# A change to a kernel

A Trainium2 kernel in Tile for eight cores. Each change is traced through the code before it is run; then its result is given, and at the end why.

## The inputs

From the reference program:

~~~python
kernel_name = 'mk_xattn_ffn_d1_seqx_r2_6a3d5d'
~~~

The reference program's inputs, by name, type and shape, before any split over the cores:

~~~text
x: bfloat16 [2, 2048, 512]
ctx_1024: bfloat16 [2, 128, 512]
L0_xattn_Wq: bfloat16 [512, 512]
L0_xattn_Wk: bfloat16 [512, 512]
L0_xattn_Wv: bfloat16 [512, 512]
L0_xattn_Wo: bfloat16 [512, 512]
L0_xattn_gq: bfloat16 [32]
L0_xattn_bq: bfloat16 [32]
L0_xattn_gk: bfloat16 [32]
L0_xattn_bk: bfloat16 [32]
L0_ffn_Win: bfloat16 [512, 64]
L0_ffn_bin_: bfloat16 [64]
L0_ffn_W1: bfloat16 [64, 16]
L0_ffn_b1: bfloat16 [64, 16]
L0_ffn_W2: bfloat16 [64, 16]
L0_ffn_b2: bfloat16 [64]
L0_ffn_Wout: bfloat16 [64, 512]
L0_ffn_bout: bfloat16 [512]
~~~

## The kernel

This version passes the check below.

~~~python
import concourse.bass as bass
import concourse.tile as tile
from concourse import mybir
from concourse.libnrt import PhysicalAddress
from concourse.replica_groups import get_dma_mask_from_physical, logical_to_physical_core_id
BF = mybir.dt.bfloat16
F32 = mybir.dt.float32
ACT = mybir.ActivationFunctionType
ALU = mybir.AluOpType
AX = mybir.AxisListType
ENG = mybir.EngineType
D = 512
H = 16
HD = 32
KV = 128
M = 64
NT = 4
EPS = 1e-5
SCALE = 1.0 / float(HD) ** 0.5
BOUND = 30.0
ORDER = (
    "cT n10 consts cTe na0 k rl0 rx0 ke n11 na1 rl1 n30 rx1 kc ksq n31 xT0 xTe0 kv n12 kln gp kex fl xT1 q0 "
    "gpp n13 kn g4 qh0 na2 na3 xTe1 gc q1 rl2 rx2 qe0 tm kb gb c0 vv qe1 tme sq0 cb ec c1 nm2 vve fpp n32 vb "
    "v0 xT2 sq1 kt fpe fpw v1 xTe2 kte ln0 ex0 n33 xT3 sd ln1 q2 qn0 s0b s0a flp cs ex1 xTe3 qe2 flx wt c2 cse "
    "qn1 e0a wte q3 ww vx sq2 v2 qe3 av0a e0b r0a ln2 wwe s1b s1a sa0 av0b sa1 e1a o0a sae0 sa2 ex2 c3 r0b wwb "
    "sae1 qn2 o0b sq3 av1a sae2 oT0 wi1 r1a o1a wi0 v3 oTe0 e1b sg0 s2b s2a ln3 sc0 av1b fpc r1b e2b wo0 o1b "
    "oT1 fpool bn0 av2b r2b e2a oTe1 ba0 ex3 rsl0 av2a o2b x2e0 wo1 r2a qn3 o2a sg1 rsx0 sb0 st0 oT2 bn1 ba1 "
    "ste0 oTe2 s3b rsl1 x2e1 s3a wi2 h0 sc1 wo2 hh0 rsx1 e3b sg2 e3a sb1 bn2 st1 ste1 g0 av3b sc2 ba2 gT0 av3a "
    "x2e2 h1 r3b fi0a rsl2 r3a f0a fi0b o3b y0a rsx2 sb2 f0b wi3 o3a hh1 y0b oT3 st2 ste2 h2 g1 oTe3 hh2 wo3 "
    "bn3 fi1a gT1 f1a fi1b f1b ba3 y1a y1b rsl3 sa3 sg3 sae3 sc3 g2 rsx3 sb3 fi2a st3 x2e3 gT2 f2a ste3 fi2b "
    "f2b fi3b y2a h3 hh3 fi3a g3 y2b gT3 f3b f3a y3a y3b"
).split()
GROUPS = {"near": (1, 2, 3), "far": (4, 5, 6, 7)}
PIECES = [n for n in ORDER if n[0] == "y"]
ON_ACT = frozenset((
    "cTe ke xTe0 xTe1 qe1 oTe1 sb0 ste0 oTe2 x2e1 gT0 x2e2 y0a sb2 y0b oTe3 gT1 y1a y1b gT2 ste3 y2a y2b gT3 "
    "y3a"
).split())
ON_POOL = frozenset((
    "n32 n33 qn1 qn2 qn3"
).split())
ON_F32 = frozenset((
    "xTe3"
).split())
HALVED = ""
POST = "oT oTe wi wo bn x2e ba rsl rsx sg sc sb st ste h hh g gT fi f y".split()
HEAT = {"": 9, "cT": 5, "k": 4}
def swapped(r):
    return (r & 1) | ((r & 2) << 1) | ((r & 4) >> 1)
def input_shard_spec():
    return {
        "x": ("core_b", ("core_a", "hbm"), None),
        "ctx_1024": ("core_b", None, None),
        "L0_xattn_Wk": (None, ("core_a", "hbm")),
        "L0_xattn_Wv": (None, ("core_a", "hbm")),
    }
def kernel(tc, ins, outs):
    nc = tc.nc
    out = outs[0]
    x = ins["x"]
    ctx = ins["ctx_1024"]
    xt_view = x[:, :, :].rearrange("b (p t) d -> p (b t) d", t=NT)
    out_view = out[:, :, :].rearrange("b (r p t) d -> p (b r) t d", t=NT, p=128)
    from contextlib import ExitStack
    with ExitStack() as es:
        const = es.enter_context(tc.tile_pool(name="const", bufs=1))
        work = es.enter_context(tc.tile_pool(name="work", bufs=NT))
        ps_s = es.enter_context(tc.tile_pool(name="ps_s", bufs=2, space=bass.MemoryType.PSUM))
        ps = es.enter_context(tc.tile_pool(name="ps", bufs=4, space=bass.MemoryType.PSUM))
        recvs = [const.tile([128, 8, NT, D], BF, name=f"recv{i}") for i in range(2)]
        ysends = [const.tile([128, NT, D], BF, name=f"ysend{i}") for i in range(2)]
        knall = const.tile([128, 8, 128], BF, name="knall")
        vall = const.tile([128, 8, 128], BF, name="vall")
        wwall = const.tile([128, 8, M], BF, name="wwall")
        cc = es.enter_context(tc.collective(replica_groups=[list(range(8))],
                                         shared_outs=[r[:] for r in recvs] + [knall[:], vall[:], wwall[:]],
                                         sems=2 * len(PIECES) + 4))
        nc.scalar.preload_act_table_set("natural_log_exp_and_others")
        x_sb = const.tile([128, NT, D], BF, name="x_sb")
        c_sb = const.tile([128, D], BF, name="c_sb")
        wk = const.tile([128, 4, 128], BF, name="wk")
        wq = const.tile([128, 4, D], BF, name="wq")
        wv = const.tile([128, 4, 128], BF, name="wv")
        wo = const.tile([128, 4, D], BF, name="wo")
        win = const.tile([128, 4, M], BF, name="win")
        wout = const.tile([M + 1, D], BF, name="wout")
        gv = const.tile([HD, 3], BF, name="gv")
        fp = const.tile([M, 50], BF, name="fp")
        def wview(n):
            return ins[n][:, :].rearrange("(k p) n -> p k n", p=128)
        nc.sync.dma_start(x_sb[:, 0], xt_view[:, 0])
        nc.sync.dma_start(c_sb[:], ctx[0, :, :])
        nc.sync.dma_start(wk[:], ins["L0_xattn_Wk"][:, :].rearrange("(p k) n -> p k n", k=4))
        nc.sync.dma_start(x_sb[:, 1], xt_view[:, 1])
        for h in range(2):
            nc.sync.dma_start(wq[:, :, h * 256:(h + 1) * 256], wview("L0_xattn_Wq")[:, :, h * 256:(h + 1) * 256])
        nc.sync.dma_start(x_sb[:, 2], xt_view[:, 2])
        nc.sync.dma_start(x_sb[:, 3], xt_view[:, 3])
        for i, n in enumerate(("gq", "gk", "bq")):
            nc.sync.dma_start(gv[:, i:i + 1], ins["L0_xattn_" + n][:].unsqueeze(1))
        nc.sync.dma_start(wv[:], ins["L0_xattn_Wv"][:, :].rearrange("(p k) n -> p k n", k=4))
        ident = const.tile([128, 128], BF, name="ident")
        blk = const.tile([128, 4, HD], BF, name="blk")
        dup = const.tile([M, 2, M], BF, name="dup")
        eye2 = const.tile([128, M], BF, name="eye2")
        mean = const.tile([128, 128], BF, name="mean")
        epst = const.tile([128, 1], F32, name="epst")
        gT4 = const.tile([M + 1, NT, 128], BF, name="gT4")
        zeros = const.tile([128, 128], BF, name="zeros")
        nc.vector.memset(zeros[:], 0.0)
        nc.vector.memset(epst[:], EPS)
        nc.vector.memset(blk[:], 1.0 / HD)
        nc.vector.memset(mean[:], 1.0 / D)
        nc.vector.memset(gT4[M:M + 1, :, :], 1.0)
        with tc.manual_schedule(engines={ENG.Pool}):
            nc.gpsimd.memset(ident[:], 1.0)
            nc.gpsimd.affine_select(out=ident[:], in_=ident[:], pattern=[[-1, 128]], compare_op=ALU.is_equal,
                                    fill=0.0, base=0, channel_multiplier=1)
            nc.gpsimd.affine_select(out=blk[:], in_=blk[:], pattern=[[-HD, 4], [0, HD]], compare_op=ALU.is_ge,
                                    fill=0.0, base=0, channel_multiplier=1)
            nc.gpsimd.affine_select(out=blk[:], in_=blk[:], pattern=[[HD, 4], [0, HD]], compare_op=ALU.is_ge,
                                    fill=0.0, base=HD - 1, channel_multiplier=-1)
            nc.gpsimd.dma_start(fp[:, 0:16], ins["L0_ffn_W1"][:, :])
            nc.gpsimd.dma_start(fp[:, 16:32], ins["L0_ffn_b1"][:, :])
            nc.gpsimd.dma_start(fp[:, 32:48], ins["L0_ffn_W2"][:, :])
            nc.gpsimd.dma_start(fp[:, 48:49], ins["L0_ffn_bin_"][:].unsqueeze(1))
            nc.gpsimd.dma_start(fp[:, 49:50], ins["L0_ffn_b2"][:].unsqueeze(1))
            nc.gpsimd.tensor_copy(dup[:], ident[0:M, 0:M].unsqueeze(1).to_broadcast([M, 2, M]))
            nc.gpsimd.tensor_tensor(eye2[:], ident[:, 0:M], ident[:, M:2 * M], ALU.add)
        blk2 = blk[:].rearrange("p a b -> p (a b)")
        cen = const.tile([128, 128], BF, name="cen")
        one = const.tile([HD, 1], BF, name="one")
        nc.vector.memset(one[:], 1.0)
        warm = ps_s.tile([128, 2, 4, 128], F32, name="warm", tag="s")
        def heat(n):
            for _ in range(n):
                nc.tensor.matmul(warm[:, 0, 0, :], zeros[:], zeros[:],
                                 start=True, stop=True)
        rep = const.tile([HD, 4, HD], BF, name="rep")
        gp = const.tile([HD, 2], BF, name="gp")
        gsq = const.tile([HD, 2], F32, name="gsq")
        gfl = const.tile([HD, 2], BF, name="gfl")
        flag = const.tile([1, 1], mybir.dt.int32, name="flag")
        g4 = const.tile([128, 2], F32, name="g4")
        gc = const.tile([128, 128], BF, name="gc")
        tmat = const.tile([128, 128], BF, name="tmat")
        gbsel = const.tile([128, 4], BF, name="gbsel")
        cT = const.tile([128, 4, 128], BF, name="cT")
        kT = const.tile([128, 128], BF, name="kT")
        kn = const.tile([128, 128], BF, name="kn")
        vloc = const.tile([128, 128], BF, name="vloc")
        kt = const.tile([128, 4, 128], BF, name="kt")
        ec = const.tile([128, H], F32, name="ec")
        vx = const.tile([128, H, HD + 1], BF, name="vx")
        pf = const.tile([128, 25], F32, name="pf")
        bb = const.tile([128, 8], F32, name="bb")
        w1e = const.tile([128, 8, 128], BF, name="w1e")
        nb1e = const.tile([128, 8, 128], BF, name="nb1e")
        w2sel = const.tile([128, 8, 128], BF, name="w2sel")
        nc.vector.memset(w2sel[:], 0.0)
        wb = const.tile([M, 16], F32, name="wb")
        gcon = const.tile([M, 1], F32, name="gcon")
        winc = const.tile([128, 4, M], BF, name="winc")
        mv1 = const.tile([128, NT, 2], F32, name="mv1")
        rs1 = const.tile([128, NT, 1], F32, name="rs1")
        nm1 = const.tile([128, NT, 1], F32, name="nm1")
        sd1 = const.tile([128, NT, 1], F32, name="sd1")
        wchT = const.tile([128, 4, 128], BF, name="wchT")
        wwl = const.tile([128, M], BF, name="wwl")
        out_set = [0]
        P = {}
        S = {}
        def psum(n, shape, dt=F32):
            P[n] = ps.tile(shape, dt, name="p_" + n, tag="m")
            return P[n]
        def sbuf(n, t, shape, dt=BF):
            S[n + t] = work.tile(shape, dt, name=n)
            return S[n + t]
        def evac(n, dst, src):
            if n in ON_ACT:
                nc.scalar.copy(dst, src)
            else:
                nc.vector.tensor_copy(dst, src)
        def transposes(n, en, src, ks):
            mm = en in ON_ACT or en in ON_F32
            p = psum(n, [128, len(ks), 128], F32 if mm else BF)
            for z, k in enumerate(ks):
                blk_k = src[:, k, :] if n == "cT" else src[:, k * 128:(k + 1) * 128]
                if mm:
                    nc.tensor.matmul(p[:, z, :], blk_k, ident[:], start=True, stop=True)
                else:
                    nc.tensor.transpose(p[:, z, :], blk_k, ident[:])
        def proj_T(n, w, rhsT, dts):
            if n not in P:
                psum(n, [128, 4, 128])
            for dt in dts:
                for k in range(4):
                    nc.tensor.matmul(P[n][:, dt, :], w[:, k, dt * 128:(dt + 1) * 128], rhsT[:, k, :],
                                     start=(k == 0), stop=(k == 3))
        def rsqrt_eps(dst, tmp, var):
            nc.scalar.activation(tmp, var, ACT.Ln, bias=epst[0:var.shape[0], 0:1])
            nc.scalar.activation(dst, tmp, ACT.Exp, scale=-0.5)
        def consts():
            nc.vector.tensor_tensor(cen[:], ident[:], blk2, ALU.subtract)
            nc.vector.tensor_copy(rep[:], ident[0:HD, 0:HD].unsqueeze(1).to_broadcast([HD, 4, HD]))
        def gp_():
            nc.vector.tensor_tensor(gp[:, 0:1], gv[:, 0:1], gv[:, 1:2], ALU.mult)
            nc.vector.tensor_tensor(gp[:, 1:2], gv[:, 2:3], gv[:, 1:2], ALU.mult)
        def fl():
            nc.gpsimd.tensor_tensor(gsq[:], gp[:], gp[:], ALU.mult)
            nc.gpsimd.tensor_scalar(gfl[:], gsq[:], BOUND * BOUND / HD, None, ALU.is_gt)
        def flp():
            p = psum("flp", [1, 1])
            for z in range(2):
                nc.tensor.matmul(p[:], one[:], gfl[:, z:z + 1], start=(z == 0), stop=(z == 1))
        def flx():
            nc.vector.tensor_copy(flag[:], P["flp"][:])
        def gpp():
            nc.tensor.matmul(psum("gpp", [128, 2])[:], rep[:].rearrange("p a b -> p (a b)"), gp[:],
                             start=True, stop=True)
        def g4_():
            nc.vector.tensor_copy(g4[:], P["gpp"][:])
        def gc_():
            nc.vector.tensor_scalar(gc[:], cen[:], g4[:, 0:1], None, ALU.mult)
        def gb_():
            nc.vector.tensor_scalar(gbsel[:], blk[:, :, 0], g4[:, 1:2], float(HD), ALU.mult, ALU.mult)
        def tm():
            nc.tensor.matmul(psum("tm", [128, 128])[:], cen[:], gc[:], start=True, stop=True)
        def tme():
            nc.vector.tensor_copy(tmat[:], P["tm"][:])
        def cT_():
            transposes("cT", "cTe", c_sb[:].rearrange("s (p k) -> s k p", k=4), range(4))
        def cTe():
            evac("cTe", cT[:], P["cT"][:])
        def k_():
            p = psum("k", [128, 128])
            for k in range(4):
                nc.tensor.matmul(p[:], wk[:, k, :], cT[:, k, :], start=(k == 0), stop=(k == 3))
        def ke():
            evac("ke", kT[:], P["k"][:])
        def kc():
            nc.tensor.matmul(psum("kc", [128, 128])[:], cen[:], kT[:], start=True, stop=True)
        def ksq():
            nc.scalar.activation(sbuf("sq", "k", [128, 128])[:], P["kc"][:], ACT.Square)
        def kv():
            nc.tensor.matmul(psum("kv", [128, 128])[:], blk2, S["sqk"][:], start=True, stop=True)
        def kln():
            nc.scalar.activation(sbuf("lnv", "k", [128, 128], F32)[:], P["kv"][:], ACT.Ln, bias=epst[:, 0:1])
        def kex():
            nc.scalar.activation(sbuf("rr", "k", [128, 128])[:], S["lnvk"][:], ACT.Exp, scale=-0.5)
        def kn_():
            nc.vector.tensor_tensor(kn[:], P["kc"][:], S["rrk"][:], ALU.mult)
        def share(dst, src, sem):
            inc = cc.remote_dma_broadcast_einops(dst[:], src[:], remote_sem=sem, repeat="R p f -> S p R f")
            cc.wait_inc(sem, inc, acquire=[dst[:]])
        def kb():
            share(knall, kn, cc.sems[2 * len(PIECES) + 1])
            nc.gpsimd.memset(wo[0:1, 0, 0:1], 0.0)
            nc.sync.dma_start(wo[:], wview("L0_xattn_Wo"))
            nc.sync.dma_start(win[:], wview("L0_ffn_Win"))
            nc.sync.dma_start(wout[0:M, :], ins["L0_ffn_Wout"][:, :])
            nc.sync.dma_start(wout[M:M + 1, :], ins["L0_ffn_bout"][:].unsqueeze(0))
        def vb():
            share(vall, vloc, cc.sems[2 * len(PIECES) + 2])
        def kt_():
            nc.tensor.matmul(psum("kt", [128, 2, 2, 128])[:], tmat[:],
                             knall[:].rearrange("p (a r) k -> p a r k", a=2)[:, :, bass.ds(b_pe * 2, 2), :],
                             start=True, stop=True)
        def kte():
            evac("kte", kt[:].rearrange("p (a r) k -> p a r k", a=2), P["kt"][:])
        def cb():
            p = psum("cb", [128, H])
            for dt in range(4):
                nc.tensor.matmul(p[:, dt * 4:dt * 4 + 4], knall[:, bass.ds(b_pe * 2 + dt // 2 * 4 + dt % 2, 1), :].squeeze(1), gbsel[:],
                                 start=True, stop=True)
        def ec_():
            nc.scalar.activation(ec[:], P["cb"][:], ACT.Exp, scale=SCALE)
        def vv():
            p = psum("vv", [128, 128])
            for k in range(4):
                nc.tensor.matmul(p[:], cT[:, k, :], wv[:, k, :], start=(k == 0), stop=(k == 3))
        def vve():
            evac("vve", vloc[:], P["vv"][:])
        def vbatch():
            v_ = vall[:].rearrange("p (a r) (h d) -> p a (r h) d", a=2, d=HD)[:, :, bass.ds(b_dve * 8, 8), :]
            return vx[:].rearrange("p (a j) d -> p a j d", a=2)[:, :, :, 0:HD], v_
        def vx_():
            dst, v_ = vbatch()
            nc.vector.tensor_tensor(dst, v_, ec[:].rearrange("p (a j) -> p a j", a=2).unsqueeze(3).to_broadcast([128, 2, 8, HD]),
                                    ALU.mult)
            nc.vector.tensor_copy(vx[:, :, HD:HD + 1], ec[:].unsqueeze(2))
        def fpp():
            nc.tensor.matmul(psum("fpp", [128, 50])[:], dup[:].rearrange("p a b -> p (a b)"), fp[:],
                             start=True, stop=True)
        def fpe():
            p = P["fpp"]
            nc.vector.tensor_copy(pf[:, 24:25], p[:, 48:49])
            for jj in range(2):
                sl = slice(jj * M, (jj + 1) * M)
                nc.vector.tensor_copy(pf[sl, 0:24].rearrange("p (i j) -> p i j", i=3),
                                      p[sl, 0:48].rearrange("p (i j) -> p i j", i=3)[:, :, jj * 8:jj * 8 + 8])
        def fpw():
            nc.vector.scalar_tensor_tensor(bb[:], pf[:, 0:8], pf[:, 24:25], pf[:, 8:16], ALU.mult, ALU.add)
        def fpc():
            nc.vector.scalar_tensor_tensor(wb[:], fp[:, 0:16], pf[0:M, 24:25], fp[:, 16:32], ALU.mult, ALU.add)
            nc.vector.tensor_tensor(wb[:], wb[:], fp[:, 32:48], ALU.mult)
            nc.vector.tensor_reduce(gcon[:], wb[:], AX.X, ALU.add)
            nc.vector.tensor_tensor(gcon[:], gcon[:], fp[:, 49:50], ALU.add)
        def fpool():
            nc.gpsimd.tensor_copy(w1e[:], pf[:, 0:8].unsqueeze(2).to_broadcast([128, 8, 128]))
            nc.gpsimd.tensor_scalar(nb1e[:], bb[:].unsqueeze(2).to_broadcast([128, 8, 128]), -1.0, 0.0,
                                    ALU.mult, ALU.add)
            nc.gpsimd.tensor_tensor(w2sel[:, :, 0:M], eye2[:].unsqueeze(1).to_broadcast([128, 8, M]),
                                    pf[:, 16:24].unsqueeze(2).to_broadcast([128, 8, M]), ALU.mult)
        def cs_():
            p = psum("cs", [128, M])
            for k in range(4):
                nc.tensor.matmul(p[:], mean[:], win[:, k, :], start=(k == 0), stop=(k == 3))
        def cse():
            nc.vector.tensor_tensor(winc[:], win[:], P["cs"][:].unsqueeze(1).to_broadcast([128, 4, M]), ALU.subtract)
        def wt():
            transposes("wt", "wte", wo[:, bass.ds(pid_pe % 4, 1), :].squeeze(1), range(4))
        def wte():
            evac("wte", wchT[:], P["wt"][:])
        def ww():
            p = psum("ww", [128, M])
            for k in range(4):
                nc.tensor.matmul(p[:], wchT[:, k, :], winc[:, k, :], start=(k == 0), stop=(k == 3))
        def wwe():
            evac("wwe", wwl[:], P["ww"][:])
        def wwb():
            share(wwall, wwl, cc.sems[2 * len(PIECES) + 3])
        def sd():
            nc.gpsimd.tensor_scalar(sd1[:], mv1[:, :, 1:2], EPS, 0.0, ALU.add, ALU.add)
            nc.gpsimd.tensor_tensor(sd1[:], sd1[:], rs1[:], ALU.mult)
        def n1(t, i):
            nc.vector.bn_stats(sbuf("l1st", t, [128, 6], F32)[:], x_sb[:, i, :])
        def na(t, i):
            nc.vector.bn_aggr(mv1[:, i, :], S["l1st" + t][:])
        def rl(t, i):
            j = slice(i, NT if i == 2 else i + 1)
            nc.scalar.activation(rs1[:, j, :], mv1[:, j, 1:2], ACT.Ln, bias=epst[:, 0:1])
        def rx(t, i):
            j = slice(i, NT if i == 2 else i + 1)
            nc.scalar.activation(rs1[:, j, :], rs1[:, j, :], ACT.Exp, scale=-0.5)
        def nm(t, i):
            nc.gpsimd.tensor_tensor(nm1[:, 2:NT, :], mv1[:, 2:NT, 0:1], rs1[:, 2:NT, :], ALU.mult)
            nc.gpsimd.tensor_scalar(nm1[:, 2:NT, :], nm1[:, 2:NT, :], -1.0, 0.0, ALU.mult, ALU.add)
        def n3(t, i):
            xh = sbuf("xh", t, [128, D])
            if "n3" + t in ON_POOL:
                nc.gpsimd.tensor_scalar(xh[:], x_sb[:, i, :], rs1[:, i, :], nm1[:, i, :], ALU.mult, ALU.add)
            else:
                nc.vector.tensor_scalar(xh[:], x_sb[:, i, :], mv1[:, i, 0:1], rs1[:, i, :], ALU.subtract, ALU.mult)
        def xT(t, i):
            transposes("xT" + t, "xTe" + t, S["xh" + t], range(4))
        def xTe(t, i):
            evac("xTe" + t, sbuf("xT", t, [128, 4, 128])[:], P["xT" + t][:])
        def q(t, i):
            proj_T("q" + t, wq, S["xT" + t], range(2 if t == "0" else 4))
        def qh(t, i):
            proj_T("q" + t, wq, S["xT" + t], range(2, 4))
        def qe(t, i):
            evac("qe" + t, sbuf("qT", t, [128, 4, 128])[:], P["q" + t][:])
        def c(t, i):
            nc.tensor.matmul(psum("c" + t, [128, 4, 128])[:], cen[:], S["qT" + t][:], start=True, stop=True)
        def sq(t, i):
            nc.scalar.activation(sbuf("sq", t, [128, 4, 128])[:], P["c" + t][:], ACT.Square)
        def v(t, i):
            nc.tensor.matmul(psum("v" + t, [128, 4, 128])[:], blk2, S["sq" + t][:], start=True, stop=True)
        def ln(t, i):
            nc.scalar.activation(sbuf("lnv", t, [128, 4, 128], F32)[:], P["v" + t][:], ACT.Ln, bias=epst[:, 0:1])
        def ex(t, i):
            nc.scalar.activation(sbuf("rr", t, [128, 4, 128])[:], S["lnv" + t][:], ACT.Exp, scale=-0.5)
        def qn(t, i):
            e_ = nc.gpsimd if "qn" + t in ON_POOL else nc.vector
            e_.tensor_tensor(sbuf("qn", t, [128, 4, 128])[:], S["qT" + t][:], S["rr" + t][:], ALU.mult)
        def s(t, i, h):
            if h == "b":
                return
            ps4 = [ps_s.tile([128, 2, 4, 128], F32, name="p_s", tag="s") for _ in "ab"]
            P["s" + t + "a"], P["s" + t + "b"] = ps4
            for dt in range(4):
                for r in range(4):
                    nc.tensor.matmul(ps4[r // 2][:, r % 2, dt, :], kt[r * HD:(r + 1) * HD, dt, :],
                                     S["qn" + t][r * HD:(r + 1) * HD, dt, :], start=True, stop=True)
        def e(t, i, h):
            nc.scalar.activation(sbuf("pr" + h, t, [128, 2, 4, 128])[:], P["s" + t + h][:], ACT.Exp, scale=SCALE)
        def av(t, i, h):
            p = psum("av" + t + h, [128, 2, 4, HD + 1])
            for rr in range(2):
                r = "ab".index(h) * 2 + rr
                for dt in range(4):
                    nc.tensor.matmul(p[:, rr, dt, :], S["pr" + h + t][:, rr, dt, :], vx[:, dt * 4 + r, :],
                                     start=True, stop=True)
        def r(t, i, h):
            nc.vector.reciprocal(sbuf("rd" + h, t, [128, 2, 4, 1], F32)[:], P["av" + t + h][:, :, :, HD:HD + 1])
        def o(t, i, h):
            if "o" + t not in S:
                sbuf("o", t, [128, H, HD])
            ov = S["o" + t][:].rearrange("p (a r) d -> p r a d", r=4)
            r0 = "ab".index(h) * 2
            nc.vector.tensor_tensor(ov[:, r0:r0 + 2], P["av" + t + h][:, :, :, 0:HD],
                                    S["rd" + h + t][:].to_broadcast([128, 2, 4, HD]), ALU.mult)
        def half(h, n):
            return range(n) if h is None else range("ab".index(h) * n // 2, ("ab".index(h) + 1) * n // 2)
        def halved(t):
            return t in HALVED and not out_set[0]
        def cols(h):
            return slice(half(h, D)[0], half(h, D)[-1] + 1)
        def oT(t, i, h=None):
            n = t + (h or "")
            transposes("oT" + n, "oTe" + n, S["o" + t][:].rearrange("p h d -> p (h d)"), half(h, 4))
        def oTe(t, i, h=None):
            n = t + (h or "")
            evac("oTe" + n, sbuf("oT", n, [128, len(half(h, 4)), 128])[:], P["oT" + n][:])
        def wi(t, i, h=None):
            p = psum("wo" + t + (h or ""), [128, len(half(h, D))])
            nc.tensor.matmul(p[:], ident[:], x_sb[:, i, cols(h)], start=True, stop=False)
        def wo_(t, i, h=None):
            for k in range(4):
                oTk = S["oT" + t][:, k, :] if h is None else S["oT" + t + "ab"[k // 2]][:, k % 2, :]
                nc.tensor.matmul(P["wo" + t + (h or "")][:], oTk, wo[:, k, cols(h)], start=False, stop=(k == 3))
        def x2e(t, i, h=None):
            if "x2" + t not in S:
                sbuf("x2", t, [128, D])
            evac("x2e" + t + (h or ""), S["x2" + t][:, cols(h)], P["wo" + t + (h or "")][:])
        def bn(t, i, h=None):
            if "l2st" + t not in S:
                sbuf("l2st", t, [128, 2, 6], F32)
            nc.vector.bn_stats(S["l2st" + t][:, 1 if h == "b" else 0, :], P["wo" + t + (h or "")][:])
        def ba(t, i):
            st_ = S["l2st" + t][:, 0:2 if halved(t) else 1, :]
            nc.vector.bn_aggr(sbuf("mv", t, [128, 2], F32)[:], st_)
        def rsl(t, i):
            nc.scalar.activation(sbuf("rs", t, [128, 1], F32)[:], S["mv" + t][:, 1:2], ACT.Ln, bias=epst[:, 0:1])
        def rsx(t, i):
            nc.scalar.activation(S["rs" + t][:], S["rs" + t][:], ACT.Exp, scale=-0.5)
        def sa(t, i):
            p = psum("sa" + t, [128, M])
            for k in range(4):
                nc.tensor.matmul(p[:], S["xT" + t][:, k, :], winc[:, k, :], start=(k == 0), stop=(k == 3))
        def sae(t, i):
            nc.vector.tensor_scalar(sbuf("sae", t, [128, M], F32)[:], P["sa" + t][:], sd1[:, i, :], None, ALU.mult)
        def sg(t, i):
            p = psum("sg" + t, [128, M])
            for k in range(4):
                nc.tensor.matmul(p[:], S["oT" + t][:, k, :], wwall[:, k, :], start=(k == 0), stop=(k == 3))
        def sc(t, i):
            nc.vector.tensor_tensor(sbuf("sc", t, [128, M])[:], P["sg" + t][:], S["sae" + t][:], ALU.add)
        def sb(t, i):
            d = sbuf("sd", t, [128, 2, M])
            src = S["sc" + t][:].unsqueeze(1).to_broadcast([128, 2, M])
            if "sb" + t in ON_ACT:
                nc.scalar.activation(d[:], src, ACT.Copy, scale=S["rs" + t][:, 0:1])
            else:
                nc.vector.tensor_scalar(d[:], src, S["rs" + t][:, 0:1], None, ALU.mult)
        def st(t, i):
            nc.tensor.matmul(psum("st" + t, [128, 128])[:], S["sd" + t][:].rearrange("p a m -> p (a m)"),
                             ident[:], start=True, stop=True)
        def ste(t, i):
            evac("ste" + t, sbuf("sT", t, [128, 128])[:], P["st" + t][:])
        def h_(t, i, h=None):
            n = len(half(h, 8))
            j = slice(half(h, 8)[0], half(h, 8)[-1] + 1)
            nc.vector.tensor_tensor(sbuf("h", t + (h or ""), [128, n, 128])[:],
                                    S["sT" + t][:].unsqueeze(1).to_broadcast([128, n, 128]), w1e[:, j, :], ALU.mult)
        def hh(t, i, h=None):
            n = t + (h or "")
            j = slice(half(h, 8)[0], half(h, 8)[-1] + 1)
            nc.vector.tensor_tensor(S["h" + n][:], S["h" + n][:], nb1e[:, j, :], ALU.max)
        def g(t, i, h=None):
            if "g" + t not in P:
                psum("g" + t, [128, 128])
            for z, j in enumerate(half(h, 8)):
                nc.tensor.matmul(P["g" + t][:], w2sel[:, j, :], S["h" + t + (h or "")][:, z, :],
                                 start=(j == 0), stop=(j == 7))
        def gT_(t, i):
            if "gT" + t in ON_ACT:
                nc.scalar.activation(gT4[0:M, i, :], P["g" + t][0:M, :], ACT.Identity, bias=gcon[:, 0:1])
            else:
                nc.vector.tensor_scalar(gT4[0:M, i, :], P["g" + t][0:M, :], gcon[:, 0:1], None, ALU.add)
        def fi(t, i, h=None):
            p = psum("f" + t + (h or ""), [128, len(half(h, D))])
            nc.tensor.matmul(p[:], ident[:], S["x2" + t][:, cols(h)], start=True, stop=False)
        def f(t, i, h=None):
            nc.tensor.matmul(P["f" + t + (h or "")][:], gT4[:, i, :], wout[:, cols(h)], start=False, stop=True)
        def y(t, i, h=None):
            evac("y" + t + (h or ""), ysends[out_set[0]][:, i, cols(h)], P["f" + t + (h or "")][:])
        steps = dict(consts=consts, gp=gp_, fl=fl, flp=flp, flx=flx, gpp=gpp, g4=g4_, gc=gc_, gb=gb_, tm=tm, tme=tme, cT=cT_, cTe=cTe, k=k_,
                     ke=ke, kc=kc, ksq=ksq, kv=kv, kln=kln, kex=kex, kn=kn_, kb=kb, vb=vb, vve=vve, kt=kt_, kte=kte, cb=cb, ec=ec_, vv=vv,
                     vx=vx_, fpp=fpp, fpe=fpe, fpw=fpw, fpc=fpc, fpool=fpool, cs=cs_, cse=cse, wt=wt, wte=wte, ww=ww, wwe=wwe, wwb=wwb, sd=sd)
        tile_steps = dict(n1=n1, na=na, rl=rl, rx=rx, nm=nm, n3=n3, xT=xT, xTe=xTe, q=q, qh=qh, qe=qe, c=c, sq=sq, v=v, ln=ln,
                          ex=ex, qn=qn, s=s, e=e, av=av, r=r, o=o, oT=oT, oTe=oTe, wi=wi, wo=wo_, x2e=x2e, bn=bn,
                          ba=ba, rsl=rsl, rsx=rsx, sa=sa, sae=sae, sc=sc, sg=sg, sb=sb, st=st, ste=ste, h=h_, hh=hh, g=g,
                          gT=gT_, fi=fi, f=f, y=y)
        with tc.manual_schedule(engines={ENG.PE, ENG.Activation, ENG.DVE, ENG.Pool}):
            pid_pe = nc.tensor.partition_id()
            b_pe = (pid_pe // 2) % 2
            b_dve = (nc.vector.partition_id() // 2) % 2
            heat(HEAT[""])
            for name in ORDER:
                if name in steps:
                    steps[name]()
                elif name[-1] in "ab":
                    tile_steps[name[:-2]](name[-2], int(name[-2]), name[-1])
                else:
                    tile_steps[name[:-1]](name[-1], int(name[-1]))
                heat(HEAT.get(name, 0))
        def exchange(z0, pieces):
            recv, ysend = recvs[z0], ysends[z0]
            for arm in tc.SwitchCoreId([ENG.Pool, ENG.SP], n=256):
                lr = arm.logical % 8
                blk_ = swapped(lr)
                base = (arm.logical - lr) % 128
                def phys(rank):
                    return logical_to_physical_core_id(base + rank, arm.pa.node_id)
                def mask(rank):
                    return get_dma_mask_from_physical(phys(rank), phys(0))
                if lr == 0 and z0 == 0:
                    cc.wait_entry_barrier(synchronizes=[])
                def incs(g):
                    return sum(bin(mask(swapped(o))).count("1") for o in GROUPS[g])
                def send(t, h, sem):
                    pa = PhysicalAddress.from_phys(phys(0), node_id=arm.pa.node_id)
                    cc.remote_dma(recv[:, blk_, t, cols(h)], ysend[:, t, cols(h)], remote_sem=cc.sems[sem],
                                  pid=pa.pnc, routing_id=pa.rid, dma_engine_mask=mask(lr))
                if z0:
                    sem = 2 * len(PIECES)
                    if lr != 0:
                        send(slice(0, NT), None, sem)
                        continue
                    cc.wait_inc(cc.sems[sem], sum(incs(g) for g in GROUPS), acquire=[recv[:, 1:8]])
                    nc.sync.dma_start(out_view[:, 0], ysend[:])
                    nc.sync.dma_start(out_view[:, 1:8].rearrange("p r t d -> p r (t d)"),
                                      recv[:, 1:8].rearrange("p r t d -> p r (t d)"))
                    continue
                j = 0
                for t, parts in pieces:
                    if lr == 0:
                        nc.sync.dma_start(out_view[:, 0, t], ysend[:, t])
                        for k, (h, g) in enumerate((h, g) for h in parts for g in GROUPS):
                            rows = slice(GROUPS[g][0], GROUPS[g][-1] + 1)
                            cc.wait_inc(cc.sems[j + k], incs(g), acquire=[recv[:, rows, t, cols(h)]])
                            nc.sync.dma_start(out_view[:, rows, t, cols(h)], recv[:, rows, t, cols(h)])
                    else:
                        for k, h in enumerate(parts):
                            send(t, h, j + 2 * k + (blk_ in GROUPS["far"]))
                    j += 2 * len(parts)
        parts_of = {}
        for n in PIECES:
            parts_of.setdefault(int(n[1]), []).append(n[2:] or None)
        exchange(0, list(parts_of.items()))
        unsafe = nc.values_load(flag[0:1, 0:1], min_val=0, max_val=2 * HD)
        with tc.If(unsafe > 0):
            out_set[0] = 1
            gbB = const.tile([128, 128], BF, name="gbB")
            nc.vector.tensor_copy(gbB[:], g4[:, 1:2].to_broadcast([128, 128]))
            kng = const.tile([128, 4, 128], BF, name="kng")
            nc.vector.tensor_copy(kng[:].rearrange("p (a r) k -> p a r k", a=2),
                                  knall[:].rearrange("p (a r) k -> p a r k", a=2)[:, :, bass.ds(b_dve * 2, 2), :])
            nc.vector.tensor_copy(*vbatch())
            for i in range(NT):
                t = str(i)
                sbuf("o", t, [128, H, HD])
                ov = S["o" + t][:].rearrange("p (a r) d -> p r a d", r=4)
                for r_ in range(4):
                    sm = psum("sm", [128, 4, 128])
                    rows = slice(r_ * HD, (r_ + 1) * HD)
                    for dt in range(4):
                        nc.tensor.matmul(sm[:, dt, :], S["qn" + t][rows, dt, :], kt[rows, dt, :], start=True, stop=False)
                        nc.tensor.matmul(sm[:, dt, :], gbB[rows, :], kng[rows, dt, :], start=False, stop=True)
                    mx = work.tile([128, 4, 1], F32, name="mx")
                    nc.vector.tensor_reduce(mx[:, :, 0], sm[:], AX.X, ALU.max)
                    sd_ = work.tile([128, 4, 128], F32, name="sd_")
                    nc.vector.tensor_tensor(sd_[:], sm[:], mx[:].to_broadcast([128, 4, 128]), ALU.subtract)
                    pm = work.tile([128, 4, 128], BF, name="pm")
                    nc.scalar.activation(pm[:], sd_[:], ACT.Exp, scale=SCALE)
                    den = work.tile([128, 4, 1], F32, name="den")
                    nc.vector.tensor_reduce(den[:, :, 0], pm[:], AX.X, ALU.add)
                    nc.vector.reciprocal(den[:], den[:])
                    pt = psum("pt", [128, 4, 128], BF)
                    for dt in range(4):
                        nc.tensor.transpose(pt[:, dt, :], pm[:, dt, :], ident[:])
                    pT = work.tile([128, 4, 128], BF, name="pT")
                    nc.vector.tensor_copy(pT[:], pt[:])
                    av_ = psum("avm", [128, 4, HD])
                    for dt in range(4):
                        nc.tensor.matmul(av_[:, dt, :], pT[:, dt, :], vx[:, dt * 4 + r_, 0:HD], start=True, stop=True)
                    nc.vector.tensor_tensor(ov[:, r_], av_[:], den[:].to_broadcast([128, 4, HD]), ALU.mult)
                for key in ("x2", "l2st"):
                    S.pop(key + t)
                P.pop("g" + t)
                for name in POST:
                    tile_steps[name](t, i)
            exchange(1, [])
~~~

## The check

Each version is built for the chip and then run in the instruction-level simulator with its race detector on. The run must end, and the outputs must be finite and agree with the reference within bounds. A version can fail by a data race, a semaphore race, a deadlock, NaN or inf, wrong values, a read of memory that it has not written, or a refusal by the build. The simulator fills memory that was never written with NaN and refuses most reads of bytes that still belong to an earlier tile. Tile gives a tile its slot at its first write; tiles of one tag take their slots in the order in which the code first writes them, while other ready work may be reordered; a deadlock over slots is found when the kernel is built.

## Change 1, to the kernel above

~~~diff
--- before.py
+++ after.py
@@ -19,28 +19,27 @@
 SCALE = 1.0 / float(HD) ** 0.5
 BOUND = 30.0
 ORDER = (
-    "cT n10 consts cTe na0 k rl0 rx0 ke n11 na1 rl1 n30 rx1 kc ksq n31 xT0 xTe0 kv n12 kln gp kex fl xT1 q0 "
-    "gpp n13 kn g4 qh0 na2 na3 xTe1 gc q1 rl2 rx2 qe0 tm kb gb c0 vv qe1 tme sq0 cb ec c1 nm2 vve fpp n32 vb "
-    "v0 xT2 sq1 kt fpe fpw v1 xTe2 kte ln0 ex0 n33 xT3 sd ln1 q2 qn0 s0b s0a flp cs ex1 xTe3 qe2 flx wt c2 cse "
-    "qn1 e0a wte q3 ww vx sq2 v2 qe3 av0a e0b r0a ln2 wwe s1b s1a sa0 av0b sa1 e1a o0a sae0 sa2 ex2 c3 r0b wwb "
-    "sae1 qn2 o0b sq3 av1a sae2 oT0 wi1 r1a o1a wi0 v3 oTe0 e1b sg0 s2b s2a ln3 sc0 av1b fpc r1b e2b wo0 o1b "
-    "oT1 fpool bn0 av2b r2b e2a oTe1 ba0 ex3 rsl0 av2a o2b x2e0 wo1 r2a qn3 o2a sg1 rsx0 sb0 st0 oT2 bn1 ba1 "
-    "ste0 oTe2 s3b rsl1 x2e1 s3a wi2 h0 sc1 wo2 hh0 rsx1 e3b sg2 e3a sb1 bn2 st1 ste1 g0 av3b sc2 ba2 gT0 av3a "
-    "x2e2 h1 r3b fi0a rsl2 r3a f0a fi0b o3b y0a rsx2 sb2 f0b wi3 o3a hh1 y0b oT3 st2 ste2 h2 g1 oTe3 hh2 wo3 "
-    "bn3 fi1a gT1 f1a fi1b f1b ba3 y1a y1b rsl3 sa3 sg3 sae3 sc3 g2 rsx3 sb3 fi2a st3 x2e3 gT2 f2a ste3 fi2b "
-    "f2b fi3b y2a h3 hh3 fi3a g3 y2b gT3 f3b f3a y3a y3b"
+    "cT n10 na0 cTe n11 rl0 na1 k rx0 ke rl1 rx1 n30 xT0 consts n31 kc ksq xT1 xTe0 kv xTe1 n12 n13 kln na2 "
+    "kex na3 q0 gp qh0 kn kb fpp rl2 fpe q1 gpp fpw rx2 cs qe0 c0 g4 qe1 vv cse gc c1 gb nm2 tm sd n32 sq0 sq1 "
+    "v0 ln0 vve xT2 n33 vb tme kt fl v1 xT3 xTe2 kte ex0 q2 qn0 xTe3 cb s0b ln1 ex1 ec s0a flp wt qn1 qe2 flx "
+    "q3 e0b sa2 vx c2 e0a wte qe3 sq2 av0b r0b sae2 s1b s1a o0b av0a r0a sa1 ww c3 sae1 wwe o0a e1b sa0 sae0 "
+    "av1b wwb oT0 r1b sq3 v2 e1a o1b oTe0 wi0 ln2 v3 fpc av1a ex2 r1a fpool o1a wo0 qn2 oT1 s2b s2a ln3 oTe1 "
+    "bn0 ex3 sg0 wi1 e2a e2b qn3 wo1 sc0 s3b ba0 x2e0 av2a rsl0 av2b bn1 r2a s3a ba1 r2b o2a sg1 rsx0 sb0 rsl1 "
+    "o2b st0 rsx1 sc1 ste0 oT2 wi2 x2e1 sb1 h0 st1 oTe2 ste1 wo2 hh0 e3a g0 h1 sg2 e3b gT0 bn2 av3a fi0a sc2 "
+    "ba2 f0a r3a hh1 av3b x2e2 rsl2 fi0b r3b f0b o3a y0a rsx2 sb2 g1 st2 y0b o3b oT3 ste2 fi1b gT1 fi1a oTe3 "
+    "h2 f1a f1b wi3 y1b wo3 hh2 g2 y1a bn3 gT2 sa3 ba3 sae3 rsl3 sg3 sc3 fi2a rsx3 f2a sb3 y2a fi2b f2b x2e3 "
+    "st3 fi3b y2b ste3 h3 hh3 fi3a g3 gT3 f3a f3b y3a y3b"
 ).split()
 GROUPS = {"near": (1, 2, 3), "far": (4, 5, 6, 7)}
 PIECES = [n for n in ORDER if n[0] == "y"]
 ON_ACT = frozenset((
-    "cTe ke xTe0 xTe1 qe1 oTe1 sb0 ste0 oTe2 x2e1 gT0 x2e2 y0a sb2 y0b oTe3 gT1 y1a y1b gT2 ste3 y2a y2b gT3 "
-    "y3a"
+    "cTe ke xTe1 qe0 qe1 sb0 x2e1 oTe2 gT0 x2e2 y0a sb2 y0b ste2 oTe3 y1a gT2 y2a y2b ste3 gT3 y3a"
 ).split())
 ON_POOL = frozenset((
-    "n32 n33 qn1 qn2 qn3"
+    "n32 n33 qn1 qn3"
 ).split())
 ON_F32 = frozenset((
-    "xTe3"
+    "xTe2 xTe3 oTe1"
 ).split())
 HALVED = ""
 POST = "oT oTe wi wo bn x2e ba rsl rsx sg sc sb st ste h hh g gT fi f y".split()
@@ -88,17 +87,17 @@
         fp = const.tile([M, 50], BF, name="fp")
         def wview(n):
             return ins[n][:, :].rearrange("(k p) n -> p k n", p=128)
+        nc.sync.dma_start(c_sb[:], ctx[0, :, :])
         nc.sync.dma_start(x_sb[:, 0], xt_view[:, 0])
-        nc.sync.dma_start(c_sb[:], ctx[0, :, :])
         nc.sync.dma_start(wk[:], ins["L0_xattn_Wk"][:, :].rearrange("(p k) n -> p k n", k=4))
         nc.sync.dma_start(x_sb[:, 1], xt_view[:, 1])
         for h in range(2):
             nc.sync.dma_start(wq[:, :, h * 256:(h + 1) * 256], wview("L0_xattn_Wq")[:, :, h * 256:(h + 1) * 256])
         nc.sync.dma_start(x_sb[:, 2], xt_view[:, 2])
+        nc.sync.dma_start(wv[:], ins["L0_xattn_Wv"][:, :].rearrange("(p k) n -> p k n", k=4))
         nc.sync.dma_start(x_sb[:, 3], xt_view[:, 3])
         for i, n in enumerate(("gq", "gk", "bq")):
             nc.sync.dma_start(gv[:, i:i + 1], ins["L0_xattn_" + n][:].unsqueeze(1))
-        nc.sync.dma_start(wv[:], ins["L0_xattn_Wv"][:, :].rearrange("(p k) n -> p k n", k=4))
         ident = const.tile([128, 128], BF, name="ident")
         blk = const.tile([128, 4, HD], BF, name="blk")
         dup = const.tile([M, 2, M], BF, name="dup")
~~~

### Trace

1. The diff, hunk by hunk.
   - `ORDER` is permuted. It drives PE, ACT, DVE and Pool queue order, first-write order for PSUM tags "m" (4 slots) and "s" (2 slots), and `PIECES`.
   - `ON_ACT` loses `xTe0 oTe1 ste0 gT1 y1b` and gains `qe0 ste2`.
   - `ON_POOL` loses `qn2`.
   - `ON_F32` becomes `xTe2 xTe3 oTe1`.
   - The load of `c_sb` moves before `x_sb[:, 0]`, and the load of `wv` moves before `x_sb[:, 3]`.

2. Is any step lost or doubled? Families t=0..3 are each present once: n1, na, n3, xT, xTe, q, qe, c, sq, v, ln, ex, qn, s, e, av, r, o, oT, oTe, wi, wo, x2e, bn, ba, rsl, rsx, sa, sae, sg, sc, sb, st, ste, h, hh, g, gT. So are the eight fi, f and y halves, and `qh0`, `rl0-2`, `rx0-2`, `nm2`. Single steps from `consts` to `wwb` are also all there. Names parse as before.

3. Does any read precede its write in the early part?
   - `consts` (cen, rep) comes before `kc` and `gpp`.
   - `na2` and `na3` come before `rl2`, which reads `mv1[:, 2:4]`. `rx2` comes before `nm2`, `sd`, `n32` and `n33`.
   - `gp` comes before `gpp`, then `g4`, then `gc`/`gb`, then `tm`, `tme`, `kt`.
   - `fpp fpe fpw` run in that order, and `fpc`/`fpool` follow in the fifth line.
   - `kn` comes before `kb`, and `kb` before `kt` and `cb`. `vve` comes before `vb`, and `vb` before `vx`. `cb` comes before `ec`, and `ec` before `vx`.

   All writers come first.

4. `cs` now stands before `qe0`, far earlier than before. It reads `win`, whose load is traced in `kb`, behind the `wo` load, which is ordered after the Pool memset of `wo[0:1, 0, 0:1]`. Could PE at `cs`, or DVE at `cse`, hold up a cross-core arrival that Pool waits for? Every core's `kn` needs `kc`, `ksq`, `kv`, `kln`, `kex` and the steps that these read from, all ahead of `cs` on their queues, and each core's send precedes its own wait. So PE may stall there, but no cycle forms. `wt` also comes after `kb`.

5. Later data order, by tile.
   - t=0: `qn0` and `kte` come before `s0a`; `e0b`, `e0a` and `vx` before the avs; `o0b`, `o0a` before `oT0`; `wi0` before `wo0`; `wwb` before `sg0`; `sae0` before `sc0`; `fpool` before `h0`; `fpc` before `gT0`; `x2e0` before `fi0a`.
   - t=1: `o1b o1a oT1 oTe1 wo1 bn1 ba1 rsl1 rsx1 sc1 sb1 st1 ste1 h1 hh1 g1 gT1 f1a f1b` is in order.
   - t=3: `c3 sq3 v3 ln3 ex3 qn3 s3a e3a av3a`, then `o3b oT3 oTe3 wo3 bn3 ba3 rsl3 sc3 rsx3 sb3 st3 ste3 h3 hh3 g3 gT3 f3a`, is in order; `x2e3` precedes `fi3b`.

   t=2 follows the same pattern, with `ex2` before `qn2` before `s2a`.

6. Tag "s": `warm` is last written by the heat after `k`. `s0b` returns at once, and `s0a` takes both slots. `e0b` and `e0a` precede `s1a`; `e1b`, `e1a` precede `s2a`; `e2a`, `e2b` precede `s3a`. Two slots suffice.

7. Tag "m", first trips. Live tiles after each first write: cT 1, k 1, xT0 1, kc 2, xT1 3 (xT0, kc, xT1), kv 3 (kc, xT1, kv), q0 2, fpp 2 since `kn` has released kc, q1 2, gpp 3, cs 4 (q0, q1, gpp, cs). `qe0` releases q0, and c0 makes 4 again. After `g4` and `qe1`, vv makes 3. `cse` then lets c1 make 3, and tm 4 (c0, vv, c1, tm). `sq0` and `sq1` free two before v0. No first write finds a fifth live tile.

8. Tag "m", middle. xT2 2, kt 2, v1 3, xT3 4 (xT2, kt, v1, xT3). `xTe2` and `kte` precede q2 (3). cb 3, flp 3, wt 3, q3 2, sa2 3, c2 4 (wt, q3, sa2, c2). `wte`, `qe3`, `sq2` precede av0b (2). av0a 1, sa1 2, ww 3, c3 4. `o0a` precedes sa0 (2). av1b 2, oT0 3, v2 3, wo0 2, v3 2, av1a 3, oT1 3.

9. A suspicion: `sg0` is the fourth tile after wo0. If slots rotated strictly, `sg0` would need `x2e0`, which is DVE work after `sc0`, which reads sg0. That would be a cycle. In the passing order, wo1 is opened by `wi1`, and av1b is the fourth tile after it, on PE before `wo1` itself. Strict rotation would have deadlocked there, so a released slot is taken from a free set. At `sg0` only wo0 is live, because `ln3` and `oTe1` precede it. The suspicion closes.

10. Tag "m", end. wo1 3, av2a 2, av2b 3, sg1 3, st0 3, oT2 2, wo2 3, st1 3, g0 2, sg2 3, av3a 3, f0a 4 (wo2, sg2, av3a, f0a). `sc2` frees one and av3b makes 4. `x2e2` frees wo2 and f0b makes 4. `o3a` and `y0a` free two; g1 3, st2 4. `y0b`, `o3b` free two; oT3 3, f1b 3, f1a 3, wo3 3, g2 3. From there at most 3 are live. The count holds to the last trip.

11. Engine moves. `xTe0` on DVE makes `mm` false, so `xT0` becomes a bf16 transpose into a bf16 tile, 1 KiB of its bank. `oTe1` in `ON_F32` and `xTe2` use an identity matmul into F32 [128, 4, 128], exactly 2 KiB, one bank. `gT1` takes the `tensor_scalar` branch: one PSUM input at partition 0, F32 `gcon` per-partition scalar, bf16 output in SBUF. The Trainium skill's PSUM page lets VectorE read PSUM. `qn2` on DVE reads two SBUF tiles that both start at partition 0. The remaining Pool steps `n32 n33 qn1 qn3` touch SBUF only. All are legal.

12. Pieces: `y1b` now precedes `y1a`, so the parts of tile 1 are [b, a] with j=4. The sender uses 4 + 2k + far: b gets 4/5, a gets 6/7. The receiver enumerates (b,near), (b,far), (a,near), (a,far) as 4..7, with the same `cols(h)`. They match.

13. Work tags: `sq`, `lnv`, `rr` have five tiles over four slots. The k tiles are last read by `kv`, `kex` and `kn`, all before the fifth write. The guarded branch reuses `POST`, with `gT1` on DVE, and stays consistent. The two load moves only reorder independent writes to `c_sb`, `x_sb`, `gv` and `wv`.

14. Weighing: no fault is found. The riskiest new access is `cs` reading `win` early while taking the fourth "m" slot. It closes because `kb` precedes `cs`, and `fpe` has released fpp. The forecast is a pass.

Verdict before the run: it passes the check (chance of passing: 90 in 100).

### Result

The version passed the check.

## Why change 1 passed

A near version read memory that it had not written, or went out of bounds:

~~~text
concourse.bass_interp.WorkerFailure: Worker process crashed during simulation: 1 (exit code 1), 2 (exit code 1), 3 (exit code 1), 4 (exit code 1), 5 (exit code 1), 6 (exit code 1), 7 (exit code 1), 8 (exit code 1)
Worker 1 raised RuntimeError: Attempt to read data for sbuf tensor win_123 (id: 19) accessed memory that's uninitialized
(The other workers' errors are in this exception's `raised`, and on stderr.)
~~~

From that version to this one (the hunks that bear on the fault; one other is left out):

~~~diff
--- before.py
+++ after.py
@@ -20,23 +20,22 @@
 BOUND = 30.0
 ORDER = (
-    "n10 cT consts na0 cTe k n11 na1 rl0 rx0 n30 rl1 xT0 rx1 ke n31 xTe0 n12 n13 kc xT1 ksq na2 q0 na3 kv qh0 "
-    "xTe1 gp fpp kln kex fpe rl2 q1 kn gpp cs qe0 fpw c0 rx2 g4 qe1 cse kb gc vv sq0 gb nm2 vve n32 c1 n33 tm "
-    "v0 xT2 tme sq1 ln0 kt ex0 xT3 xTe2 v1 kte vb q2 qn0 xTe3 ln1 qe2 cb s0b ex1 s0a fl sa0 ec sd q3 c2 sae0 "
-    "e0b e0a sq2 vx av0b qe3 wt qn1 fpool r0b s1b wte s1a sa1 av0a ww e1a o0b c3 sq3 sae1 r0a wwe v2 o0a av1a "
-    "oT0 wi0 r1a e1b o1a v3 oTe0 ln2 ex2 fpc av1b r1b wo0 o1b qn2 ln3 oT1 s2b oTe1 wwb bn0 ex3 s2a sg0 wi1 e2b "
-    "e2a wo1 sc0 qn3 ba0 rsl0 x2e0 s3b bn1 av2b rsx0 r2b x2e1 ba1 av2a sb0 s3a sg1 r2a rsl1 sa2 o2b o2a st0 "
-    "sc1 oT2 rsx1 sae2 ste0 sb1 h0 oTe2 sa3 sae3 wi2 st1 sg2 ste1 hh0 sc2 wo2 g0 h1 e3b fi0a av3b e3a bn2 gT0 "
-    "hh1 f0a x2e2 y0a ba2 rsl2 rsx2 av3a r3b r3a fi0b f0b y0b g1 o3b o3a oT3 sb2 st2 gT1 fi1a f1a ste2 h2 wi3 "
-    "fi1b oTe3 wo3 hh2 bn3 f1b flp y1a y1b g2 sg3 flx fi2a ba3 gT2 sc3 rsl3 rsx3 f2a fi2b y2a sb3 f2b y2b st3 "
-    "ste3 x2e3 fi3a h3 hh3 fi3b g3 gT3 f3a y3a f3b y3b"
+    "cT n10 na0 cTe n11 rl0 na1 k rx0 ke rl1 rx1 n30 xT0 consts n31 kc ksq xT1 xTe0 kv xTe1 n12 n13 kln na2 "
+    "kex na3 q0 gp qh0 kn kb fpp rl2 fpe q1 gpp fpw rx2 cs qe0 c0 g4 qe1 vv cse gc c1 gb nm2 tm sd n32 sq0 sq1 "
+    "v0 ln0 vve xT2 n33 vb tme kt fl v1 xT3 xTe2 kte ex0 q2 qn0 xTe3 cb s0b ln1 ex1 ec s0a flp wt qn1 qe2 flx "
+    "q3 e0b sa2 vx c2 e0a wte qe3 sq2 av0b r0b sae2 s1b s1a o0b av0a r0a sa1 ww c3 sae1 wwe o0a e1b sa0 sae0 "
+    "av1b wwb oT0 r1b sq3 v2 e1a o1b oTe0 wi0 ln2 v3 fpc av1a ex2 r1a fpool o1a wo0 qn2 oT1 s2b s2a ln3 oTe1 "
+    "bn0 ex3 sg0 wi1 e2a e2b qn3 wo1 sc0 s3b ba0 x2e0 av2a rsl0 av2b bn1 r2a s3a ba1 r2b o2a sg1 rsx0 sb0 rsl1 "
+    "o2b st0 rsx1 sc1 ste0 oT2 wi2 x2e1 sb1 h0 st1 oTe2 ste1 wo2 hh0 e3a g0 h1 sg2 e3b gT0 bn2 av3a fi0a sc2 "
+    "ba2 f0a r3a hh1 av3b x2e2 rsl2 fi0b r3b f0b o3a y0a rsx2 sb2 g1 st2 y0b o3b oT3 ste2 fi1b gT1 fi1a oTe3 "
+    "h2 f1a f1b wi3 y1b wo3 hh2 g2 y1a bn3 gT2 sa3 ba3 sae3 rsl3 sg3 sc3 fi2a rsx3 f2a sb3 y2a fi2b f2b x2e3 "
+    "st3 fi3b y2b ste3 h3 hh3 fi3a g3 gT3 f3a f3b y3a y3b"
 ).split()
 GROUPS = {"near": (1, 2, 3), "far": (4, 5, 6, 7)}
 PIECES = [n for n in ORDER if n[0] == "y"]
 ON_ACT = frozenset((
-    "cTe ke xTe1 qe0 qe1 vve x2e1 sb0 ste0 sb1 oTe2 ste1 gT0 x2e2 y0a y0b gT1 oTe3 y1a y1b y2a ste3 x2e3 gT3 "
-    "y3a"
+    "cTe ke xTe1 qe0 qe1 sb0 x2e1 oTe2 gT0 x2e2 y0a sb2 y0b ste2 oTe3 y1a gT2 y2a y2b ste3 gT3 y3a"
 ).split())
 ON_POOL = frozenset((
-    "n33 qn1 qn3"
+    "n32 n33 qn1 qn3"
 ).split())
 ON_F32 = frozenset((
~~~

`ORDER` is the order in which the steps are traced. A step that reads a buffer must follow the step that traces its load.

The place most easily broken is `win`. Its only load, `nc.sync.dma_start(win[:], wview("L0_ffn_Win"))`, stands inside `kb()`. Its first reader is `cs`, through `nc.tensor.matmul(p[:], mean[:], win[:, k, :], ...)`. Change 1 moves `cs` far forward, but its order reads `kn kb fpp rl2 fpe q1 gpp fpw rx2 cs`. The load is therefore traced first, and the read depends on it.

The near version has `kn gpp cs qe0 fpw c0 rx2 g4 qe1 cse kb`, so `cs` and `cse` both precede `kb`. A read traced before the write has no earlier write to depend on. The load can only be ordered behind it. All eight workers crashed, and worker 1's message is that `win_123` "accessed memory that's uninitialized". The message names no instruction. The reader is the `cs` matmul: the only other reader of `win`, `cse`, also reads `P["cs"]` and so runs after it.

The dependency rule comes from the code's tracing order, and the message confirms it. The other risk, slots of tag "m", closes because no first write leaves more than four live tiles.

On a chip. No chip run of this version is shown, and a pass in the simulator leaves that open.

The trace in hindsight. The forecast was right. Step 4 decided it, with the load of `win` in `kb` ahead of `cs`; step 14 named that access as the riskiest.

Step 4's question about "a cross-core arrival that Pool waits for" is false as far as it means `cc.wait_inc` in `share`: that call holds no engine itself, and later accesses of the acquired buffer wait.

Step 8, "flp 3", is false: `ln1` and `ec` precede `flp`, leaving q2 and flp, which is 2. It does not move the maximum of 4.

Step 9 inferred slot behaviour from the passing order. The clean build settles that doubt, and the run, which ended, settles the early stall of PE at `cs`.

To carry over. When a list of step names sets the tracing order and is permuted, find every load hidden inside a step (here `win` in `kb`) and check that this step comes before each reader of the buffer.
